# A change to a kernel

A Trainium2 kernel in raw Bass. Each change is traced through the code before it is run; then its result is given, and at the end why.

## The inputs

From the reference program:

~~~python
kernel_name = 'mk_vit_tower_d1_tok_img768_r4_afa6cb'
~~~

The reference program's inputs, by name, type and shape:

~~~text
x: float32 [8, 3, 128, 128]
L0_tok_ln_gamma: float32 [3840]
L0_tok_ln_beta: float32 [3840]
L0_tok_w: float32 [3840, 192]
L0_tok_b: float32 [192]
L0_attn_qkv_w: float32 [576, 192]
L0_attn_qkv_b: float32 [576]
L0_attn_out_w: float32 [192, 192]
L0_attn_out_b: float32 [192]
L0_ffn_router_w: float32 [8, 192]
L0_ffn_w1: float32 [8, 192, 768]
L0_ffn_b1: float32 [8, 768]
L0_ffn_w2: float32 [8, 768, 192]
L0_ffn_b2: float32 [8, 192]
~~~

## The kernel

This version passes the check below. Parts that the changes do not touch are left out, as marked.

~~~python
from contextlib import ExitStack
import concourse.bass as bass
from concourse import mybir
F32 = mybir.dt.float32
F32R = mybir.dt.float32r
U32 = mybir.dt.uint32
ALU = mybir.AluOpType
ACT = mybir.ActivationFunctionType
AX_X = mybir.AxisListType.X
P = 128
PATCH = 16
LN_EPS = 1e-5
HEADS = 12
STRIDE = 8
NEG = -1e30
def vit_tower(nc, x, tok_gamma, tok_beta, tok_w, tok_b, qkv_w, qkv_b, out_w, out_b,
              router_w, w1, b1, w2, b2, out):
    B, C, IMG, _ = x.shape
    D = tok_w.shape[1]
    E, _, F = w1.shape
    GRID = IMG // PATCH
    S = GRID * GRID
    T = B * S
    TT = T // P
    HD = D // HEADS
    NK = S // STRIDE
    SHIFTS = 5
    FEAT = SHIFTS * C * PATCH * PATCH
    QR = PATCH // 2
    REM = D - P
    FC = F // P
    SPAN = 3 * D + D + E
    OUT0, ROUT0 = 3 * D, 4 * D
    WROWS = 96
    HALO = 112
    NX = 8
    LMH = 2 * D + 2
    HIGH0 = D + 2
    STAGE = 2 * F + FC * D
    assert (D, HD, S, T, E, F) == (192, 16, 64, 512, 8, 768)
    with ExitStack() as ctx:
        def sb(name, shape, dt=F32):
            return ctx.enter_context(nc.sbuf_tensor(name, shape, dt))
        def sem(name):
            return ctx.enter_context(nc.semaphore(name))
        ps = ctx.enter_context(nc.psum_tensor("ps", [P, 8, 512], F32))
# ... lines 47 to 61 left out
        mask = sb("mask", [P, NK + 2])
# ... lines 63 to 66 left out
        mask_x = sb("mask_x", [P, 2, HEADS, NK + 2])
# ... lines 68 to 83 left out
        xh = big_r[:, 0:NX * T].rearrange("p (k t) -> p k t", k=NX)
# ... lines 85 to 108 left out
        wat = sb("wat", [P, 3, SPAN], F32R)
# ... lines 110 to 119 left out
        n1 = n2 = norm[:, :].rearrange("p (t n) -> p t n", t=TT)
        tiles = [a.rearrange("p (w q x) -> p w q x", w=GRID, q=QR)
                 for a in (stage0[:, 0:TT * 2 * P], stage0[:, TT * 2 * P:2 * TT * 2 * P], norm[:, :])]
        nt = sb("nt", [P, 4, T], F32R)
        G, TG = 2, 2 * P
# ... lines 125 to 128 left out
        PROWS = HEADS * (NK + 2)
# ... lines 130 to 134 left out
        b2_rows = sq[:, 0:2].rearrange("p a b t -> p (a b t)")[:, 0:E * D]
        kbd_b = sq[:, 2, 0, 0:B * 4 * NK].rearrange("p (i g k) -> p i g k", i=G, g=4)
        NS = NK + 2
# ... lines 138 to 149 left out
        NG = 4
# ... lines 151 to 176 left out
        s_wdup, s_watps, s_wathi, s_watlo = (sem(n) for n in ("s_wdup", "s_watps", "s_wathi", "s_watlo"))
# ... lines 178 to 181 left out
        s_bn, s_mv, s_ve, s_rs, s_n, s_ndup = (sem(n) for n in ("s_bn", "s_mv", "s_ve", "s_rs", "s_n", "s_ndup"))
        s_nt, s_nhi, s_nlo = (sem(n) for n in ("s_nt", "s_nhi", "s_nlo"))
        s_qt, s_qtsb, s_kt, s_kbd = (sem(n) for n in ("s_qt", "s_qtsb", "s_kt", "s_kbd"))
        s_vps, s_vbd, s_tok, s_vtok = (sem(n) for n in ("s_vps", "s_vbd", "s_tok", "s_vtok"))
        s_mask, s_maskx, s_prod, s_nearps, s_nearsb, s_sps, s_mx, s_sub, s_exp, s_rden = (
            sem(n) for n in ("s_mask", "s_maskx", "s_prod", "s_nearps", "s_nearsb", "s_sps", "s_mx", "s_sub", "s_exp", "s_rden"))
        s_ptps, s_pt, s_pv, s_nvp, s_nv, s_pvn, s_ao, s_aodup = (
            sem(n) for n in ("s_ptps", "s_pt", "s_pv", "s_nvp", "s_nv", "s_pvn", "s_ao", "s_aodup"))
        s_vbias, s_row, s_at, s_ahi, s_alo, s_op, s_h2 = (
            sem(n) for n in ("s_vbias", "s_row", "s_at", "s_ahi", "s_alo", "s_op", "s_h2"))
# ... lines 192 to 194 left out
        d_b2, s_b2add = (sem(n) for n in ("d_b2", "s_b2add"))
# ... lines 196 to 200 left out
        XB = [1, 2, 3, 4, 5, 6]
        HB = [1, 2, 7, 3]
        HB_OF = [0, 1, None, 2]
        WB = [5, 0, 6, 5]
        EMB0, SQB, UB, BETAB = 1, 6, 0, 7
        NTB, QB, KB, VB, VRB, NB, SB = (6, 5), (2, 4), (1, 3), (6, 5), (1, 6, 3, 5), (2, 4), (0, 7)
        PTB, PVB, ATB, OB, N2B = (2, 4), (0, 7), (1, 6), (2, 4), (3, 5)
        RB, VBB, RTB = 7, 5, 6
        EARLY = 3
        LAG = 3
        HPB = [0, 1, 2, 3]
        AB = [4, 5, 6, 7]
        MERGES = [(0, c, s) for s in range(SHIFTS) for c in (0, 1)]
# ... lines 214 to 216 left out
        def merged(half, c, s=SHIFTS - 1):
            return MERGES.index((half, c, s)) + 1
        WGROUPS = [(0, 0, 4, 0), (1, 0, 4, 0), (0, 4, 4, 384), (1, 4, 4, 384)]
        XGROUPS = 2 * C
        OFF = [0, 1, -1, PATCH, -PATCH]
        def pieces(first, last):
            cut = first + (last - first) // 16 * 16
            return [(first, cut)] + [(cut, last)] * (cut < last)
        def loads_of(half, s):
            lo = half * P + OFF[s]
            return 16 * len(pieces(max(0, lo), min(2 * P, lo + P)))
        def gather_halo(k):
            px = img.rearrange("p c q (w x) -> p w c q x", x=PATCH)
            q_edge = QR - 1 if k == 0 else 0
            nc.vector.tensor_copy(halo_g[:, k, 1:GRID, 0:3 * QR].rearrange("p w (c q) -> p w c q", c=C),
                                  px[:, 0:GRID - 1, :, :, PATCH - 1]).then_inc(s_gather, 1)
            nc.vector.tensor_copy(halo_g[:, k, 0:GRID - 1, 3 * QR:6 * QR].rearrange("p w (c q) -> p w c q", c=C),
                                  px[:, 1:GRID, :, :, 0]).then_inc(s_gather, 1)
            nc.vector.tensor_copy(halo_g[:, k, :, 64:HALO].rearrange("p w (c x) -> p w c x", c=C),
                                  px[:, :, :, q_edge, :]).then_inc(s_gather, 1)
        GATHERS = 3
        def retile(copy_op, c):
            copy_op(tiles[c], img[:, c].rearrange("p q (w x) -> p w q x", x=PATCH)).then_inc(s_tile[c], 1)
        def split_low(pool, e, slot):
            split_low_w1(pool, e, slot)
            split_low_w2(pool, e, slot)
        def split_low_w1(pool, e, slot):
            st, ws = staged[slot], wsplit[slot]
            pool.wait_ge(s_w1hi, e * 2 + 1)
            nc.gpsimd.tensor_tensor(ws[:, W1L:W1L + F], st[:, 0:F], ws[:, W1H:W1H + F].bitcast(F32),
                                    ALU.subtract).then_inc(s_w1m, 1)
            pool.wait_ge(s_w1m, e + 1)
            pool.wait_ge(s_w1hi, e * 2 + 2)
            nc.gpsimd.tensor_tensor(ws[REM:P, W1R:W1R + F], st[REM:P, F:2 * F],
                                    ws[REM:P, W1R:W1R + F].bitcast(F32), ALU.subtract).then_inc(s_w1lo, 1)
            pool.wait_ge(s_w1lo, e + 1)
        def split_low_w2(pool, e, slot):
            st, ws = staged[slot], wsplit[slot]
            pool.wait_ge(s_w1lo, e + 1)
            pool.wait_ge(s_w2hi, e * 2 + 2)
            w2v = ws[:, W2S:].rearrange("p (c n) -> p c n", c=FC)
            nc.gpsimd.tensor_tensor(w2v[:, :, 0:D], st[:, 2 * F:].rearrange("p (c n) -> p c n", c=FC),
                                    w2v[:, :, D:].bitcast(F32), ALU.subtract).then_inc(s_w2lo, 1)
        def copy(o, a):
            return nc.scalar.activation(o, a, ACT.Copy)
        def split_high(slot, part):
            st, ws = staged[slot], wsplit[slot]
            if part < 2:
                to = (W1H, W1R)[part]
                copy(ws[:, to:to + F], st[:, part * F:(part + 1) * F]).then_inc(s_w1hi, 1)
            else:
                c = slice((part - 2) * FC // 2, (part - 1) * FC // 2)
                copy(ws[:, W2S:].rearrange("p (c n) -> p c n", c=FC)[:, c, D:],
                     st[:, 2 * F:].rearrange("p (c n) -> p c n", c=FC)[:, c]).then_inc(s_w2hi, 1)
        def small_dmas(sp):
            def every(ap):
                return ap.unsqueeze(0).broadcast_to([P, ap.shape[0]])
# ... lines 274 to 279 left out
            for n, (o, m) in enumerate(((0, P), (P, REM), (D, P), (D + P, REM))):
                sp.dma_start(bqk[0:m, n:n + 1], qkv_b[o:o + m].unsqueeze(1),
                             allow_slow_non_contiguous=True).then_inc(d_bqk, 16)
            for rows, n, o in ((slice(0, P), 0, 2 * D), (slice(0, REM), 1, 2 * D + P), (slice(REM, P), 1, 2 * D + P)):
                sp.dma_start(bias_v[rows, n:n + 1], qkv_b[o:o + rows.stop - rows.start].unsqueeze(1),
                             allow_slow_non_contiguous=True).then_inc(d_bqk, 16)
        SMALL_DMAS, BQK_DMAS = 4, 7
        def triple(dst, x_of, w_of, x_stationary, first=True, last=True):
            order = ((0, 0), (0, 1), (1, 0), (2, 2), (3, 2)) if x_stationary else \
                ((0, 0), (1, 0), (0, 1), (2, 2), (3, 2))
            for n, (a, b) in enumerate(order):
                lhs, rhs = (x_of(a), w_of(b)) if x_stationary else (w_of(b), x_of(a))
                mm = nc.tensor.matmul(dst, lhs, rhs, start=(first and n == 0), stop=(last and n == 4))
            return mm
        HALO_W_DMAS = 3 * C
        def load_expert(sp, e, slot):
            st = staged[slot]
            w1e, w2e = w1[bass.ds(e, 1)], w2[bass.ds(e, 1)]
            sp.dma_start(st[:, 0:F], w1e[:, 0:P, :].rearrange("o p f -> (o p) f")).then_inc(d_stage[slot], 16)
            for half in range(2):
                sp.dma_start(st[half * REM:half * REM + REM, F:2 * F],
                             w1e[:, P:D, :].rearrange("o p f -> (o p) f")).then_inc(d_stage[slot], 16)
            sp.dma_start(st[:, 2 * F:].rearrange("p (c n) -> p c n", c=FC),
                         w2e.rearrange("o (c p) n -> (o p) c n", p=P)).then_inc(d_stage[slot], 16)
        STAGE_DMAS = 4
        @block.sync
        def _(sp):
# ... lines 307 to 321 left out
            for c in range(C):
                sp.dma_start(w_halo[QR * c:QR * (c + 1)], pv[:, 0, 1, c]).then_inc(d_halo_w, 16)
                sp.dma_start(w_halo[QR * (C + c):QR * (C + c + 1)], pv[:, PATCH - 1, 2, c]).then_inc(d_halo_w, 16)
                above_below = bass.AP(tensor=tok_w.tensor, offset=(3 * C + c) * D,
                                      ap=[[SHIFTS * C * D, PATCH], [last_row * D, 2], [1, D]])
                sp.dma_start(w_halo[64 + PATCH * c:64 + PATCH * (c + 1)], above_below).then_inc(d_halo_w, 16)
            sp.dma_start(tokb_row[:], tok_b.unsqueeze(0)).then_inc(d_tokb, 16)
            small_dmas(sp)
            sp.wait_ge(s_xt, XGROUPS)
            load_expert(sp, 0, 0)
            sp.wait_ge(s_ht, 4)
            load_expert(sp, 1, 1)
            sp.wait_ge(s_sps, G)
            sp.dma_start(b2_rows, b2.rearrange("e d -> (e d)").unsqueeze(0).broadcast_to([P, E * D])).then_inc(d_b2, 16)
            sp.wait_ge(s_first_cols, 2)
            for t in range(TT):
                sp.wait_ge(s_vtok, t + 1)
                for a, z in pieces(1, P):
                    sp.dma_start(vv[a:z, t, 1], vv[a - 1:z - 1, t, 0]).then_inc(d_prev[t], 16)
            with sp.Fori(1, E // 2) as i:
                for slot in range(2):
                    sp.wait_ge(s_w1lo, i * 2 + slot - 1)
                    sp.wait_ge(s_w2lo, i * 2 + slot - 1)
                    load_expert(sp, i * 2 + slot, slot)
            for t in range(TT):
                sp.wait_ge(s_acc, E * TT + t + 1)
                sp.dma_start(out[t * 2:t * 2 + 2].rearrange("b s d -> (b s) d"),
                             acc[:, t]).then_inc(d_out, 16)
            sp.wait_ge(d_out, 16 * TT)
        @block.gpsimd
        def _(pool):
            nc.gpsimd.memset(gb_nat[:, :, 2, :], 1.0).then_inc(c_ones, 1)
            step = [0]
            def then(ins):
                step[0] += 1
                ins.then_inc(c_pool, 1)
                pool.wait_ge(c_pool, step[0])
# ... lines 359 to 369 left out
            for k in range(2):
                for first, count, base, per in ((0, QR, 0, PATCH), (C * QR, QR, 1 - PATCH, PATCH),
                                                 (64, PATCH, k * (PATCH - P), 1)):
                    to = pick[:, k, first:first + C * count].rearrange("p (c n) -> p c n", c=C)
                    nc.gpsimd.affine_select(out=to, in_=to, compare_op=ALU.not_equal, fill=1.0, base=base,
                                            pattern=[[0, C], [-per, count]], channel_multiplier=1).then_inc(c_pick, 1)
            nc.gpsimd.memset(halo_g, 0.0).then_inc(c_gath0, 1)
            then(nc.gpsimd.memset(column[:], 0.0))
# ... lines 378 to 419 left out
            then(nc.gpsimd.tensor_tensor(tri_p[:], tri[:],
                                         group8[:, :].unsqueeze(1).broadcast_to([P, NK, 8]), ALU.mult))
            then(nc.gpsimd.memset(near[:], 0.0))
            then(nc.gpsimd.affine_select(out=near[:], in_=near[:], compare_op=ALU.not_equal, fill=NEG,
                                         base=0, pattern=[[-1, 2], [-8, 16]], channel_multiplier=1))
            then(nc.gpsimd.affine_select(out=near[:, 1], in_=near[:, 1], compare_op=ALU.not_equal, fill=NEG,
                                         base=0, pattern=[[-S, 16]], channel_multiplier=1))
            for e in range(E):
                nc.gpsimd.memset(iota_e[:, e:e + 1], float(e)).then_inc(c_mask, 1)
            pool.wait_ge(s_wlo, 2 * C + 1)
            pool.wait_ge(s_beta, 1)
            nc.gpsimd.memset(vv[0:1, :, 1], 0.0).then_inc(s_first_cols, 1)
            nc.gpsimd.memset(qk_prod[:, :, 1, :, 0:1], 0.0).then_inc(s_first_cols, 1)
            split_low_w1(pool, 0, 0)
            def rstd(which, g):
                pool.wait_ge(s_ve, which * G + g + 1)
                nc.gpsimd.tensor_tensor(rs[:, which, 2 * g:2 * g + 2], ve[:, which, 2 * g:2 * g + 2],
                                        neg_half[:, 0:2], ALU.pow).then_inc(s_rs, 1)
            pool.wait_ge(c_ones, 3)
            for g in range(G):
                ts = slice(2 * g, 2 * g + 2)
                pool.wait_ge(s_stat, g + 1)
                nc.gpsimd.tensor_tensor(st4[:, 5, ts], st4[:, 4, ts], neg_half[:, ts], ALU.pow).then_inc(s_pow, 1)
                if g == 0:
                    rstd(0, 0)
            rstd(0, 1)
            pool.wait_ge(s_nlo, 1)
            split_low_w2(pool, 0, 0)
            def near_values(g):
                ts = slice(2 * g, 2 * g + 2)
                pool.wait_ge(s_exp, g + 1)
                for s in range(2):
                    nc.gpsimd.tensor_tensor(part_sum[g][:, s].rearrange("p t (g d) -> p t g d", d=HD),
                                            vv[:, ts, s].rearrange("p t (g d) -> p t g d", d=HD),
                                            pr[:, ts, :, NK + s].unsqueeze(3).broadcast_to([P, 2, HEADS, HD]),
                                            ALU.mult).then_inc(s_nvp, 1)
                pool.wait_ge(s_nvp, 2 * g + 2)
                nc.gpsimd.tensor_tensor(part_sum[g][:, 0], part_sum[g][:, 0], part_sum[g][:, 1],
                                        ALU.add).then_inc(s_nv, 1)
# ... lines 459 to 475 left out
        def _(act):
# ... lines 477 to 481 left out
            act.wait_ge(c_ones, 1)
            copy(gb[:, :, 0].rearrange("p h (k c) -> p h k c", c=C), gb_nat[:, :, :, 0:C]).then_inc(s_gb0, 1)
            for g in range(XGROUPS):
                c, wh = g // 2, g % 2
                act.wait_ge(s_xt, g + 1)
                src = ps[:, XB[g], :].rearrange("p (w y k b) -> p k b y w", w=4, k=2, b=B)
                for out_t, s_done in ((xh, s_xhi), (sq, s_xsq)):
# ... lines 489 to 492 left out
                    dst = dst.rearrange("p k (b y w) -> p k b y w", b=B, w=GRID)[:, :, :, :, 4 * wh:4 * wh + 4]
                    nc.scalar.activation(dst, src, ACT.Copy if out_t is xh else ACT.Square).then_inc(s_done, 1)
            for k in range(2):
                for wh in range(2):
                    act.wait_ge(s_ht, 2 * k + wh + 1)
                    src = ps[:, HB[2 * k + wh], :].rearrange("p (w y h b) -> p h b y w", w=4, b=B, h=2)
                    dst = x_halo[:, k].rearrange("p (b y w) -> p b y w", b=B, y=GRID)[:, :, :, 4 * wh:4 * wh + 4]
                    copy(dst[0:64], src[0:64, k]).then_inc(s_hcopy, 1)
                    to, of = ((1, 0), (0, 1))[k]
                    rows = GRID - 1
                    copy(dst[64:HALO, :, to:to + rows], src[64:HALO, 1 - k, :, of:of + rows]).then_inc(s_hcopy, 1)
            def merged_high(half, c):
                act.wait_ge(s_merge, merged(half, c))
                copy(wlmh[:, half * C + c, HIGH0:], w_sum[:, half, c]).then_inc(s_whi, 1)
            def small_high(n):
                rem, _, _, col = WGROUPS[n]
                act.wait_ge(s_watps, n + 1)
                width = 384 if col == 0 else SPAN - 384
                copy(wat[:, 2 if rem else 0, col:col + width], ps[:, WB[n], 0:width]).then_inc(s_wathi, 1)
            act.wait_ge(s_m, 1)
            copy(wlmh[:, 0:2 * C, D:D + 2].rearrange("p (h c) k -> p h c k", h=2),
                 mcol[:, :, :].unsqueeze(2).broadcast_to([P, 2, C, 2])).then_inc(s_mw, 1)
            act.wait_ge(c_ones, 3)
            copy(wlmh[0:HALO, 2 * C:NX, D:D + 2],
                 ones_f[0:HALO, 0:4].rearrange("p (k n) -> p k n", k=2)).then_inc(s_mw, 1)
            act.wait_ge(s_hcopy, 8)
            act.wait_ge(s_hedge, 2)
            copy(xh[0:HALO, 2 * C:NX], x_halo[0:HALO]).then_inc(s_hhi, 1)
            merged_high(0, 0)
            merged_high(0, 1)
# ... lines 523 to 527 left out
            act.wait_ge(s_merge, MERGES.index("halo 1") + 1)
            copy(wlmh[0:HALO, 2 * C:NX, HIGH0:], wm_halo[0:HALO]).then_inc(s_whi, 1)
            nc.scalar.activation(sq_halo[0:HALO], x_halo[0:HALO], ACT.Square).then_inc(s_hsq, 1)
            act.wait_ge(d_small, 16 * SMALL_DMAS)
            copy(wraw[:, 0:8, D:], wraw[:, 0:8, P:D]).then_inc(s_wdup, 1)
            copy(wraw[0:E, 8, D:], wraw[0:E, 8, P:D]).then_inc(s_wdup, 1)
            act.wait_ge(s_beta, 1)
            copy(beta_part, ps[:, BETAB, 0:D]).then_inc(s_betapart, 1)
            merged_high(1, 0)
            merged_high(1, 1)
            act.wait_ge(s_sumsq, 1)
            copy(sq_part, ps[:, SQB, :]).then_inc(s_sqpart, 1)
            small_high(0)
            merged_high(1, 2)
            small_high(1)
            act.wait_ge(s_beta, 2)
            copy(u_bias[:], ps[:, BETAB, 0:2 * D].rearrange("p (k n) -> p k n", k=2)).then_inc(s_bias, 1)
            nc.scalar.activation(st4[:, 1], ps[:, BETAB, 400:400 + 2 * TT:2], ACT.Copy,
                                 scale=1.0 / FEAT).then_inc(s_meansq, 1)
            small_high(2)
            act.wait_ge(d_stage[0], 16 * STAGE_DMAS)
            split_high(0, 0)
            split_high(0, 1)
            small_high(3)
            copy(b1t[:], ps[:, WB[3], 400:400 + E * FC]).then_inc(s_wathi, 1)
            split_high(0, 2)
            split_high(0, 3)
            act.wait_ge(s_mask, 2)
            copy(mask_x[:], mask[:, :].unsqueeze(1).unsqueeze(1).broadcast_to([P, 2, HEADS, NS])).then_inc(s_maskx, 1)
            def high_parts(g, ps_ready, banks, dst, done):
                act.wait_ge(ps_ready, g + 1)
                copy(dst[:, 0:4:2, g * TG:(g + 1) * TG],
                     ps[:, banks[g], :].rearrange("p (k t) -> p k t", k=2)).then_inc(done, 1)
            def transposed_q(g):
                cols = slice(g * TG, (g + 1) * TG)
                act.wait_ge(s_qt, g + 1)
                nc.scalar.activation(qt[:, 0, cols], ps[:, QB[g], 0:TG], ACT.Identity,
                                     bias=bqk[:, 0:1]).then_inc(s_qtsb, 1)
                nc.scalar.activation(qt[0:REM, 1, cols], ps[0:REM, QB[g], TG:2 * TG], ACT.Identity,
                                     bias=bqk[0:REM, 1:2]).then_inc(s_qtsb, 1)
            def values(g):
                act.wait_ge(s_tok, 2 * g + 2)
                copy(vv[:, 2 * g:2 * g + 2, 0], ps[:, VB[g], 0:2 * D].rearrange("p (t n) -> p t n", t=2)).then_inc(s_vtok, 2)
            def near_rows(g):
                act.wait_ge(s_nearps, g + 1)
                copy(near_t[:, g], ps[:, NB[g], 0:TG]).then_inc(s_nearsb, 1)
            def exponentials(g):
                act.wait_ge(s_sub, g + 1)
                nc.scalar.activation(pr[:, 2 * g:2 * g + 2], sc[:, 2 * g:2 * g + 2], ACT.Exp,
                                     scale=float(HD) ** -0.5).then_inc(s_exp, 1)
            def transposed_p(g):
                act.wait_ge(s_ptps, g + 1)
                copy(ptsb[:, g * TG:(g + 1) * TG], ps[0:PROWS, PTB[g], 0:TG]).then_inc(s_pt, 1)
            def last_columns_again(which, g, dst):
                for t in (2 * g, 2 * g + 1):
                    act.wait_ge(s_n, which * TT + t + 1)
                    copy(dst[:, t, D:], dst[:, t, P:D]).then_inc(s_ndup, 1)
            last_columns_again(0, 0, n1)
            high_parts(0, s_nt, NTB, nt, s_nhi)
            act.wait_ge(d_bqk, 16 * BQK_DMAS)
            transposed_q(0)
            last_columns_again(0, 1, n1)
            values(0)
            high_parts(1, s_nt, NTB, nt, s_nhi)
            near_rows(0)
            transposed_q(1)
            exponentials(0)
            near_rows(1)
            transposed_p(0)
            values(1)
            exponentials(1)
            transposed_p(1)
            act.wait_ge(s_emb, G)
            act.wait_ge(d_stage[1], 16 * STAGE_DMAS)
            split_high(1, 0)
            for g in range(G):
                act.wait_ge(s_ao, g + 1)
                copy(ao[:, 2 * g:2 * g + 2, D:], ao[:, 2 * g:2 * g + 2, P:D]).then_inc(s_aodup, 1)
                high_parts(g, s_at, ATB, aot, s_ahi)
            nc.scalar.activation(table_in[:], neg_half[:, 0:1], ACT.Gelu)
# ... lines 608 to 613 left out
            def pair(i, last, first=False):
                for j in range(2 * FC):
# ... lines 616 to 619 left out
                    act.wait_ge(s_gelu, k + 1)
                    copy(g_hi[:, j % NG], gf[:, j % NG]).then_inc(s_ghi, 1)
                    if last and slot == 1 or first and slot == 0:
                        continue
# ... lines 624 to 632 left out
        def _(pe):
            pe.wait_ge(c_pool, 2)
            def shift(n):
                return band[:, BAND0 + n:BAND0 + n + P]
# ... lines 637 to 672 left out
            def rows(ch):
                return slice(0, P if ch < 2 * C else HALO)
            ORDER = (0, 1, 2, 6, 7, 3, 4, 5)
            def embed(ch, t):
                tok = slice(t * P, (t + 1) * P)
                nc.tensor.matmul(ps[:, EMB0 + t, 0:LMH], xh[rows(ch), ch, tok], wlmh[rows(ch), ch, :],
                                 start=(ch == ORDER[0]), stop=False)
                return nc.tensor.matmul(ps[:, EMB0 + t, D:LMH], xl[rows(ch), ch, tok], wlmh[rows(ch), ch, D:],
                                        start=False, stop=(ch == ORDER[-1]))
            n_beta = [0]
            BETAS = 2 * C * SHIFTS + 3
            def beta_product(columns, rows_of_w):
                n = n_beta[0]
                n_beta[0] += 1
                tile = slice(n % 4 * 32, n % 4 * 32 + 2)
                return nc.tensor.matmul(ps[tile, BETAB, 0:D], columns, rows_of_w, start=False, stop=(n >= BETAS - 4))
            def small_transposes(n):
                rem, r0, nr, _ = WGROUPS[n]
                for r in range(nr):
                    mm = nc.tensor.transpose(ps[:, WB[n], r * WROWS:(r + 1) * WROWS],
                                             wraw[:, r0 + r, rem * P:(rem + 1) * P], ident[0:WROWS, 0:WROWS])
                if r0:
                    mm = nc.tensor.transpose(ps[:, WB[n], 384:384 + E], wraw[0:E, 8, rem * P:(rem + 1) * P],
                                             ident[0:E, 0:E])
                if n == 3:
                    mm = nc.tensor.transpose(ps[:, WB[n], 400:400 + E * FC], b1raw[:], ident[0:E * FC, 0:E * FC])
                mm.then_inc(s_watps, 1)
            def beta_products(half):
                for s in range(SHIFTS):
                    pe.wait_ge(d_wsh[half][s], loads_of(half, s))
                    for c in range(C):
                        beta_product(gb[:, half, s, c:C + c + 1:C], wsh[:, s, half, c * D:(c + 1) * D])
# ... lines 705 to 750 left out
            def last_chunk(c):
                pe.wait_ge(s_wlo, C + 2 + c)
                for t in range(TT):
                    mm = embed(C + c, t)
                    if c == C - 1 and t % 2:
                        mm.then_inc(s_emb, 1)
# ... lines 757 to 764 left out
            last_chunk(2)
            pe.wait_ge(s_watlo, 1)
            small_transposes(3)
            def transposes(g, src, ready, count, banks, done, again=None):
                for r in range(2):
                    for n in range(2):
                        t = 2 * g + n
                        if r == 0:
                            pe.wait_ge(ready, count(t))
                        elif again:
                            pe.wait_ge(again, count(t))
                        mm = nc.tensor.transpose(ps[:, banks[g], r * TG + n * P:r * TG + (n + 1) * P],
                                                 src[:, t, r * P:(r + 1) * P], ident)
                mm.then_inc(done, 1)
            def nx(cols):
                return lambda a: nt[:, a, cols]
            def wx_(cols):
                return lambda b: wat[:, b, cols]
            def transposed_q(g):
                cols = slice(g * TG, (g + 1) * TG)
                triple(ps[:, QB[g], 0:TG], nx(cols), wx_(slice(0, P)), False)
                triple(ps[0:REM, QB[g], TG:2 * TG], nx(cols), wx_(slice(P, D)), False).then_inc(s_qt, 1)
            def transposed_k(g):
                cols = slice(g * TG, (g + 1) * TG)
                triple(ps[:, KB[g], 0:TG], nx(cols), wx_(slice(D, D + P)), False)
                triple(ps[0:REM, KB[g], TG:2 * TG], nx(cols), wx_(slice(D + P, 2 * D)), False).then_inc(s_kt, 1)
            def values(t):
                own = slice(t * P, (t + 1) * P)
                triple(ps[:, VB[t // 2], t % 2 * D:(t % 2 + 1) * D], nx(own), wx_(slice(2 * D, 3 * D)), True).then_inc(s_tok, 1)
            def repeated_v(t):
                pe.wait_ge(s_vtok, t // 2 * 2 + 2)
                pe.wait_ge(s_prod, t // 2 * 4 + 4)
                for n in range(2):
                    mm = nc.tensor.matmul(ps[0:PROWS, VRB[t], n * D:(n + 1) * D],
                                          sel[:, n].rearrange("p g s -> p (g s)"), vv[:, t, 0], start=True, stop=True)
                mm.then_inc(s_vps, 1)
            def masks(g):
                pe.wait_ge(s_maskx, 1)
                nc.tensor.matmul(ps[:, SB[g], 0:2 * HEADS * NS], ident, mask_x[:, :].rearrange("p t g s -> p (t g s)"),
                                 start=True, stop=False)
            def scores_of(g):
                return ps[:, SB[g], 0:2 * HEADS * NS].rearrange("p (t g s) -> p t g s", t=2, s=NS)
            def strided_scores(g):
                pe.wait_ge(s_qtsb, 2 * g + 2)
                pe.wait_ge(s_kbd, 2 * g + 2)
                for n, (m, kbd, heads) in enumerate(((P, kbd_a, slice(0, 8)), (REM, kbd_b, slice(8, HEADS)))):
                    for b in range(4 * g, 4 * g + 4):
                        rows = slice(b % 2 * S, (b % 2 + 1) * S)
                        nc.tensor.matmul(scores_of(g)[rows, b // 2 % 2, heads, 0:NK], qt[0:m, n, b * S:(b + 1) * S],
                                         kbd[0:m, g, :, b % 4 * NK:(b % 4 + 1) * NK], start=False, stop=False)
            def near_by_heads(g):
                pe.wait_ge(s_qtsb, 2 * g + 2)
                pe.wait_ge(s_prod, 4 * g + 4)
                for n, m in enumerate((P, REM)):
                    for s in range(2):
                        q = 2 * n + s
                        mm = nc.tensor.matmul(ps[32 * q:32 * q + 32, NB[g], 0:TG], head_of_row[0:m, :],
                                              qk_prod[0:m, g, s, n], start=True, stop=True)
                mm.then_inc(s_nearps, 1)
            def near_scores(g):
                pe.wait_ge(s_nearsb, g + 1)
                for t in range(2):
                    mm = nc.tensor.matmul(scores_of(g)[:, t].rearrange("p g s -> p (g s)"),
                                          near_t[:, g, t * P:(t + 1) * P], place[:, :].rearrange("p g s -> p (g s)"),
                                          start=False, stop=(t == 1))
                mm.then_inc(s_sps, 1)
            def keep_busy(count):
                for _ in range(count):
                    nc.tensor.matmul(ps[:, N2B[1], :], wat[:, 0, 0:P], wat[:, 0, 0:512], start=True, stop=True)
            def transposed_p(g):
                pe.wait_ge(s_exp, g + 1)
                for n in range(2):
                    mm = nc.tensor.transpose(ps[0:PROWS, PTB[g], n * P:(n + 1) * P],
                                             pr[:, 2 * g + n].rearrange("p g s -> p (g s)"), ident)
                mm.then_inc(s_ptps, 1)
            def strided_values(g):
                pe.wait_ge(s_vbd, 2 * g + 2)
                pe.wait_ge(s_pt, g + 1)
                for b in range(4 * g, 4 * g + 4):
                    n = b // 2 % 2
                    mm = nc.tensor.matmul(ps[b % 2 * S:(b % 2 + 1) * S, PVB[g], n * D:(n + 1) * D],
                                          ptsb[:, b * S:(b + 1) * S], vbd[0:PROWS, b], start=True, stop=True)
                mm.then_inc(s_pv, 1)
            def constant_rows(g):
                pe.wait_ge(s_pt, g + 1)
                nc.tensor.matmul(ps[:, OB[g], 0:2 * D], ones_f[0:1, :],
                                 const_row[0:1, :].unsqueeze(1).broadcast_to([1, 2, D]), start=True, stop=False)
            def projection(g):
                pe.wait_ge(s_ahi, g + 1)
                pe.wait_ge(s_alo, g + 1)
                for n in range(2):
                    tok = slice((2 * g + n) * P, (2 * g + n + 1) * P)
                    mm = triple(ps[:, OB[g], n * D:(n + 1) * D], lambda a: aot[:, a, tok],
                                wx_(slice(OUT0, OUT0 + D)), True, first=False, last=(n == 1))
                mm.then_inc(s_op, 1)
            pe.wait_ge(s_meansq, 1)
            pe.wait_ge(s_watlo, 2)
            pe.wait_ge(s_bias, 1)
            masks(0)
            masks(1)
            transposes(0, n1, s_n, lambda t: t + 1, NTB, s_nt, s_ndup)
            pe.wait_ge(s_watlo, 4)
            pe.wait_ge(s_wathi, 5)
            pe.wait_ge(d_bqk, 16 * BQK_DMAS)
            for n, (col, part) in enumerate(((0, 0), (0, 1), (1, 2))):
                mm = nc.tensor.matmul(ps[:, VBB, 0:D], bias_v[:, col:col + 1].broadcast_to([P, P]),
                                      wat[:, part, OUT0:OUT0 + D].bitcast(F32), start=(n == 0), stop=(n == 2))
            mm.then_inc(s_vbias, 1)
            pe.wait_ge(s_t2, 2)
            pe.wait_ge(s_nhi, 1)
            pe.wait_ge(s_nlo, 1)
            transposed_q(0)
            transposed_k(0)
            values(0)
            values(1)
            pe.wait_ge(s_row, 1)
            transposes(1, n1, s_n, lambda t: t + 1, NTB, s_nt, s_ndup)
            strided_scores(0)
            near_by_heads(0)
            pe.wait_ge(s_t2, TT)
            pe.wait_ge(s_nhi, 2)
            pe.wait_ge(s_nlo, 2)
            transposed_q(1)
            near_scores(0)
            transposed_k(1)
            repeated_v(0)
            repeated_v(1)
            strided_scores(1)
            near_by_heads(1)
            transposed_p(0)
            values(2)
            values(3)
            near_scores(1)
            strided_values(0)
            repeated_v(2)
            repeated_v(3)
            constant_rows(0)
            transposed_p(1)
            transposes(0, ao, s_ao, lambda t: t // 2 + 1, ATB, s_at, s_aodup)
            strided_values(1)
            constant_rows(1)
            projection(0)
            pe.wait_ge(s_vbd, TT)
            keep_busy(3)
            transposes(1, ao, s_ao, lambda t: t // 2 + 1, ATB, s_at, s_aodup)
            keep_busy(3)
            projection(1)
            keep_busy(3)
            offs = (W1H, W1L, W1R)
            def layer1(i, j):
                ws = wsplit[j // FC]
                c0 = (j % FC) * P
                if j % FC == 0:
                    pe.wait_ge(s_w1m, i * 2 + j // FC + 1)
                    pe.wait_ge(s_w1lo, i * 2 + j // FC + 1)
                triple(ps[:, HPB[j % 4], :], lambda a: n2t[:, a, :],
                       lambda b: ws[:, offs[b] + c0:offs[b] + c0 + P], False).then_inc(s_mm1, 1)
            def layer2(i, j):
                f, slot = j % FC, j // FC
# ... lines 924 to 992 left out
        def _(dve):
            def tt(o, a, b, op):
                return nc.vector.tensor_tensor(o, a, b, op)
# ... lines 996 to 999 left out
            def link(ins):
                n_chain[0] += 1
                ins.then_inc(s_dve, 1)
                dve.wait_ge(s_dve, n_chain[0])
# ... lines 1004 to 1007 left out
            def low_pixels(g):
                c, wh = g // 2, g % 2
                dve.wait_ge(s_xt, g + 1)
                src = ps[:, XB[g], :].rearrange("p (w y k b) -> p k b y w", w=4, k=2, b=B)
                def part(tensor):
                    return tensor[:, c:2 * C:C, :].rearrange("p k (b y w) -> p k b y w", b=B, w=GRID)[
                        :, :, :, :, 4 * wh:4 * wh + 4]
                dve.wait_ge(s_xsq, g + 1)
                dve.wait_ge(s_xhi, g + 1)
                tt(part(xl), src, part(xh).bitcast(F32), ALU.subtract).then_inc(s_xlo, 1)
            low_pixels(0)
            dve.wait_ge(d_img[2], 16)
# ... lines 1020 to 1055 left out
            def merge_halo(k):
                nc.vector.tensor_scalar(wm_halo[0:HALO, k], w_halo[0:HALO, k], gb_halo[0:HALO, k, 0:1],
                                        None, ALU.mult).then_inc(s_merge, 1)
            def low_weights(n, ch, source, rows):
                dve.wait_ge(s_whi, n)
                tt(wlmh[rows, ch, 0:D], source, wlmh[rows, ch, HIGH0:].bitcast(F32), ALU.subtract).then_inc(s_wlo, 1)
# ... lines 1062 to 1067 left out
            tt(picked[0:HALO], ps[0:HALO, UB, 0:60].rearrange("p (k j n) -> p k j n", k=2, j=2),
               column[0:HALO].unsqueeze(2).broadcast_to([HALO, 2, 2, SHIFTS * C]), ALU.mult).then_inc(s_picked, 1)
            merge(0, 2, 1)
            dve.wait_ge(s_picked, 1)
# ... lines 1072 to 1095 left out
            dve.wait_ge(c_mask, E)
            nc.vector.tensor_reduce(mask[:, 0:NK], tri_p[:], AX_X, ALU.add).then_inc(s_mask, 1)
            nc.vector.tensor_reduce(mask[:, NK:], near[:], AX_X, ALU.min).then_inc(s_mask, 1)
            low_weights(7, C + 2, w_sum[:, 1, 2], slice(0, P))
            def small_low_parts(groups):
                for n in groups:
                    rem, _, _, col = WGROUPS[n]
                    width = 384 if col == 0 else SPAN - 384
                    dve.wait_ge(s_wathi, n + 1 + (n == 3))
                    rows = slice(REM, P) if rem else slice(0, P)
                    tt(wat[rows, 2 if rem else 1, col:col + width], ps[rows, WB[n], 0:width],
                       wat[rows, 2 if rem else 0, col:col + width].bitcast(F32), ALU.subtract).then_inc(s_watlo, 1)
            small_low_parts((0, 1, 2))
            def patch_statistics(g):
                ts = slice(2 * g, 2 * g + 2)
                dve.wait_ge(s_emb, g + 1)
                link(nc.vector.tensor_scalar(st4[:, 0, ts].unsqueeze(2), ps[:, EMB0 + 2 * g:EMB0 + 2 * g + 2, D:D + 1],
                                             -1.0 / FEAT, None, ALU.mult))
                dve.wait_ge(s_meansq, 1)
                link(tt(st4[:, 2, ts], st4[:, 0, ts], st4[:, 0, ts], ALU.mult))
                link(tt(st4[:, 3, ts], st4[:, 1, ts], st4[:, 2, ts], ALU.subtract))
                nc.vector.tensor_scalar(st4[:, 4, ts], st4[:, 3, ts], LN_EPS, None, ALU.add).then_inc(s_stat, 1)
            def less_mean(g):
                for t in (2 * g, 2 * g + 1):
                    nc.vector.scalar_tensor_tensor(out=t_a[:, t], in0=u_sum, scalar=st4[:, 0, t:t + 1],
                                                   in1=ps[:, EMB0 + t, HIGH0:LMH], op0=ALU.mult,
                                                   op1=ALU.add).then_inc(s_t1, 1)
                for t in (2 * g, 2 * g + 1):
                    dve.wait_ge(s_t1, t + 1)
                    tt(t_a[:, t], t_a[:, t], ps[:, EMB0 + t, 0:D], ALU.add).then_inc(s_t2, 1)
            def embedding(g):
                dve.wait_ge(s_pow, g + 1)
                for t in (2 * g, 2 * g + 1):
                    dve.wait_ge(s_t2, t + 1)
                    nc.vector.scalar_tensor_tensor(out=h[:, t], in0=t_a[:, t], scalar=st4[:, 5, t:t + 1],
                                                   in1=bias_row, op0=ALU.mult, op1=ALU.add).then_inc(s_h, 1)
            def statistics(which, g, src, ready, count):
                for t in (2 * g, 2 * g + 1):
                    dve.wait_ge(ready, count(t))
                    nc.vector.bn_stats(bn[:, which, t], src[:, t]).then_inc(s_bn, 1)
                for t in (2 * g, 2 * g + 1):
                    dve.wait_ge(s_bn, which * TT + t + 1)
                    nc.vector.bn_aggr(mv[:, which, t], bn[:, which, t]).then_inc(s_mv, 1)
                dve.wait_ge(s_mv, which * TT + 2 * g + 2)
                nc.vector.tensor_scalar(ve[:, which, 2 * g:2 * g + 2].unsqueeze(2), mv[:, which, 2 * g:2 * g + 2, 1:2],
                                        LN_EPS, None, ALU.add).then_inc(s_ve, 1)
            def normalised(which, g, src, dst):
                dve.wait_ge(s_rs, which * G + g + 1)
                for t in (2 * g, 2 * g + 1):
                    nc.vector.tensor_scalar(dst[:, t, 0:D], src[:, t], mv[:, which, t, 0:1],
                                            rs[:, which, t:t + 1], ALU.subtract, ALU.mult).then_inc(s_n, 1)
            def low_parts(g, hi_ready, banks, dst, done):
                dve.wait_ge(hi_ready, g + 1)
                cols = slice(g * TG, (g + 1) * TG)
                tt(dst[:, 1:4:2, cols], ps[:, banks[g], :].rearrange("p (k t) -> p k t", k=2),
                   dst[:, 0:4:2, cols].bitcast(F32), ALU.subtract).then_inc(done, 1)
            def key_blocks(g):
                dve.wait_ge(d_bqk, 16 * BQK_DMAS)
                dve.wait_ge(s_kt, g + 1)
                for kbd, m, n, gs_ in ((kbd_a, P, 0, 8), (kbd_b, REM, 1, 4)):
                    keys = ps[0:m, KB[g], n * TG:(n + 1) * TG:STRIDE]
                    nc.vector.scalar_tensor_tensor(
                        out=kbd[0:m, g], in0=keys.unsqueeze(1).broadcast_to([m, gs_, 4 * NK]),
                        scalar=bqk[0:m, 2 + n:3 + n],
                        in1=head_of_row[0:m, 0:gs_].unsqueeze(2).broadcast_to([m, gs_, 4 * NK]),
                        op0=ALU.add, op1=ALU.mult).then_inc(s_kbd, 1)
# ... lines 1162 to 1164 left out
            embedding(0)
            statistics(0, 0, h, s_h, lambda t: t + 1)
            patch_statistics(1)
            normalised(0, 0, h, n1)
            small_low_parts((3,))
            less_mean(1)
            low_parts(0, s_nhi, NTB, nt, s_nlo)
            embedding(1)
            statistics(0, 1, h, s_h, lambda t: t + 1)
            dve.wait_ge(d_rows, 16)
            dve.wait_ge(s_vbias, 1)
            tt(const_row[:], ps[:, VBB, 0:D], outb_row[:], ALU.add).then_inc(s_row, 1)
            key_blocks(0)
            normalised(0, 1, h, n1)
            def near_products(g):
                dve.wait_ge(s_first_cols, 2)
                dve.wait_ge(s_qtsb, 2 * g + 2)
                for n, m in enumerate((P, REM)):
                    for s in range(2):
                        nc.vector.scalar_tensor_tensor(
                            out=qk_prod[0:m, g, s, n, s:TG], in0=ps[0:m, KB[g], n * TG:(n + 1) * TG - s],
                            scalar=bqk[0:m, 2 + n:3 + n], in1=qt[0:m, n, g * TG + s:(g + 1) * TG],
                            op0=ALU.add, op1=ALU.mult).then_inc(s_prod, 1)
            def v_blocks(n):
                dve.wait_ge(s_vps, n + 1)
                tt(vbd[0:PROWS, 2 * n:2 * n + 2].rearrange("p b (g d) -> p b g d", d=HD),
                   ps[0:PROWS, VRB[n], 0:2 * D].rearrange("p (b g d) -> p b g d", b=2, d=HD),
                   head_of_key[0:PROWS, :].unsqueeze(1).unsqueeze(3).broadcast_to([PROWS, 2, HEADS, HD]),
                   ALU.mult).then_inc(s_vbd, 1)
            def scores(g):
                ts = slice(2 * g, 2 * g + 2)
                dve.wait_ge(s_sps, g + 1)
                from_pe = ps[:, SB[g], 0:2 * HEADS * NS].rearrange("p (t g s) -> p t g s", t=2, s=NS)
                nc.vector.tensor_reduce(mx[:, ts], from_pe, AX_X, ALU.max).then_inc(s_mx, 1)
                dve.wait_ge(s_mx, g + 1)
                tt(sc[:, ts], from_pe, mx[:, ts].unsqueeze(3).broadcast_to([P, 2, HEADS, NS]),
                   ALU.subtract).then_inc(s_sub, 1)
            def denominators(g):
                ts = slice(2 * g, 2 * g + 2)
                dve.wait_ge(s_exp, g + 1)
                link(nc.vector.tensor_reduce(den[:, ts], pr[:, ts], AX_X, ALU.add))
                nc.vector.reciprocal(rden[:, ts], den[:, ts]).then_inc(s_rden, 1)
            def outputs(g):
                ts = slice(2 * g, 2 * g + 2)
                acc_g = part_sum[g]
                dve.wait_ge(s_pv, g + 1)
                dve.wait_ge(s_nv, g + 1)
                tt(acc_g[:, 1], acc_g[:, 0], ps[:, PVB[g], 0:2 * D].rearrange("p (t n) -> p t n", t=2),
                   ALU.add).then_inc(s_pvn, 1)
                dve.wait_ge(s_pvn, g + 1)
                dve.wait_ge(s_rden, g + 1)
                tt(ao[:, ts, 0:D].rearrange("p t (g d) -> p t g d", d=HD),
                   acc_g[:, 1].rearrange("p t (g d) -> p t g d", d=HD),
                   rden[:, ts].unsqueeze(3).broadcast_to([P, 2, HEADS, HD]), ALU.mult).then_inc(s_ao, 1)
            near_products(0)
            low_parts(1, s_nhi, NTB, nt, s_nlo)
# ... lines 1221 to 1233 left out
            def residual(g):
                dve.wait_ge(s_op, g + 1)
                ts = slice(2 * g, 2 * g + 2)
                tt(h2[:, ts], h[:, ts], ps[:, OB[g], 0:2 * D].rearrange("p (t n) -> p t n", t=2),
                   ALU.add).then_inc(s_h2, 1)
                statistics(1, g, h2, s_h2, lambda t: t // 2 + 1)
# ... lines 1240 to 1246 left out
            def two_largest():
                dve.wait_ge(s_rt, 1)
                nc.vector.tensor_copy(lg[:, :, :], ps[:, RTB, 0:TT * E].rearrange("p (t e) -> p t e", t=TT))\
                    .then_inc(s_acc, TT)
                dve.wait_ge(s_acc, TT)
                for t in range(TT):
                    nc.vector.max(top[:, t], lg[:, t]).then_inc(s_gtop, 1)
                dve.wait_ge(s_gtop, TT)
                tt(gs[:, 0], top[:, :, 1], top[:, :, 0], ALU.subtract).then_inc(s_gsub, 1)
            def their_experts():
                for t in range(TT):
                    nc.vector.max_index(topi[:, t], top[:, t], lg[:, t]).then_inc(s_gidx, 1)
                dve.wait_ge(s_gidx, TT)
                link(nc.vector.tensor_copy(topf[:], topi[:]))
                iota3 = iota_e[:, :].unsqueeze(1).broadcast_to([P, TT, E])
                for n in range(2):
                    link(tt(oh[:, n], iota3, topf[:, :, n:n + 1].broadcast_to([P, TT, E]), ALU.is_equal))
            def gate_values():
                dve.wait_ge(s_gexp, 1)
                link(nc.vector.tensor_scalar(gs[:, 0], gs[:, 1], 1.0, None, ALU.add))
                link(nc.vector.reciprocal(gs[:, 2], gs[:, 0]))
                link(tt(gs[:, 3], gs[:, 1], gs[:, 2], ALU.mult))
                for n in range(2):
                    link(tt(oh[:, n], oh[:, n], gs[:, 2 + n].unsqueeze(2).broadcast_to([P, TT, E]), ALU.mult))
                tt(gates[:], oh[:, 0], oh[:, 1], ALU.add).then_inc(s_gate, 1)
                dve.wait_ge(s_gate, 1)
            def add_bias(e, t):
                if t == 0:
                    dve.wait_ge(d_b2, 16)
                dve.wait_ge(s_acc, e * TT + t + 1)
                nc.vector.scalar_tensor_tensor(out=acc[:, t], in0=b2_rows[:, bass.ds(e * D, D)],
                                               scalar=gates[:, t, bass.ds(e, 1)], in1=acc[:, t],
                                               op0=ALU.mult, op1=ALU.add).then_inc(s_b2add, 1)
            def low_hidden(i, j):
                dve.wait_ge(s_ghi, i * (2 * FC) + j + 1)
                tt(g_lo[:, j % NG], gf[:, j % NG], g_hi[:, j % NG].bitcast(F32), ALU.subtract).then_inc(s_glo, 1)
            def add_last_expert():
                e = E - 1
                for t in range(TT):
                    dve.wait_ge(s_b2add, e * TT + t + 1)
                    dve.wait_ge(s_mm2, e * (FC * TT) + (FC - 2) * TT + 2 * t + 2)
                    nc.vector.scalar_tensor_tensor(out=acc[:, t], in0=ps[:, AB[t], 0:D],
                                                   scalar=gates[:, t, e:e + 1], in1=acc[:, t],
                                                   op0=ALU.mult, op1=ALU.add).then_inc(s_acc, 1)
# ... lines 1291 to 1329 left out
_INS = ["x", "L0_tok_ln_gamma", "L0_tok_ln_beta", "L0_tok_w", "L0_tok_b", "L0_attn_qkv_w", "L0_attn_qkv_b",
        "L0_attn_out_w", "L0_attn_out_b", "L0_ffn_router_w", "L0_ffn_w1", "L0_ffn_b1", "L0_ffn_w2", "L0_ffn_b2"]
def kernel(**inputs):
# ... lines 1333 to 1337 left out
    for name in _INS:
        a = np.ascontiguousarray(inputs[name])
        arrays[f"in_{name}"] = a
        args.append(nc.dram_tensor(f"in_{name}", a.shape, mybir.dt.from_np(a.dtype), kind="ExternalInput").ap())
# ... lines 1342 to 1344 left out
    out = nc.dram_tensor("out", (b, s, d), F32, kind="ExternalOutput").ap()
# ... lines 1346 to 1349 left out
~~~

## The check

Each version is built for the chip and then run in the instruction-level simulator with its race detector on. The run must end, and the outputs must be finite and agree with the reference within bounds. A version can fail by a data race, a semaphore race, a deadlock, NaN or inf, wrong values, a read of memory that it has not written, or a refusal by the build. The simulator fills memory that was never written with NaN and refuses most reads of bytes that still belong to an earlier tile. The race detector takes semaphore waits and drains, with what follows from them, as order. Queue order serves between TensorE's matmuls and transposes, except in the row-tile case below; on another engine it does not order a compute instruction's write after an earlier compute instruction's read, whatever the distance. It also counts as data races, when nothing orders them, two engines on one PSUM bank and 32-partition quadrant, reads included; two matmuls from different row tiles of one tiling mode into one bank and quadrant; and two Pool instructions in which different Q7 cores both read or both write the same 16 partitions, the cores being counted from each operand's start partition. A wait on an engine's compute instruction covers its earlier compute instructions. Most reads of SBUF or PSUM bytes last written under another tensor's name are refused, padding included.

## Change 1, to the kernel above

~~~diff
--- before.py
+++ after.py
@@ -331,13 +331,13 @@
             load_expert(sp, 0, 0)
             sp.wait_ge(s_ht, 4)
             load_expert(sp, 1, 1)
-            sp.wait_ge(s_sps, G)
-            sp.dma_start(b2_rows, b2.rearrange("e d -> (e d)").unsqueeze(0).broadcast_to([P, E * D])).then_inc(d_b2, 16)
             sp.wait_ge(s_first_cols, 2)
             for t in range(TT):
                 sp.wait_ge(s_vtok, t + 1)
                 for a, z in pieces(1, P):
                     sp.dma_start(vv[a:z, t, 1], vv[a - 1:z - 1, t, 0]).then_inc(d_prev[t], 16)
+            sp.wait_ge(s_sps, G)
+            sp.dma_start(b2_rows, b2.rearrange("e d -> (e d)").unsqueeze(0).broadcast_to([P, E * D])).then_inc(d_b2, 16)
             with sp.Fori(1, E // 2) as i:
                 for slot in range(2):
                     sp.wait_ge(s_w1lo, i * 2 + slot - 1)
@@ -430,7 +430,6 @@
             pool.wait_ge(s_beta, 1)
             nc.gpsimd.memset(vv[0:1, :, 1], 0.0).then_inc(s_first_cols, 1)
             nc.gpsimd.memset(qk_prod[:, :, 1, :, 0:1], 0.0).then_inc(s_first_cols, 1)
-            split_low_w1(pool, 0, 0)
             def rstd(which, g):
                 pool.wait_ge(s_ve, which * G + g + 1)
                 nc.gpsimd.tensor_tensor(rs[:, which, 2 * g:2 * g + 2], ve[:, which, 2 * g:2 * g + 2],
@@ -443,7 +442,7 @@
                 if g == 0:
                     rstd(0, 0)
             rstd(0, 1)
-            pool.wait_ge(s_nlo, 1)
+            split_low_w1(pool, 0, 0)
             split_low_w2(pool, 0, 0)
             def near_values(g):
                 ts = slice(2 * g, 2 * g + 2)
@@ -545,6 +544,8 @@
             nc.scalar.activation(st4[:, 1], ps[:, BETAB, 400:400 + 2 * TT:2], ACT.Copy,
                                  scale=1.0 / FEAT).then_inc(s_meansq, 1)
             small_high(2)
+            act.wait_ge(s_mask, 2)
+            copy(mask_x[:], mask[:, :].unsqueeze(1).unsqueeze(1).broadcast_to([P, 2, HEADS, NS])).then_inc(s_maskx, 1)
             act.wait_ge(d_stage[0], 16 * STAGE_DMAS)
             split_high(0, 0)
             split_high(0, 1)
@@ -552,8 +553,6 @@
             copy(b1t[:], ps[:, WB[3], 400:400 + E * FC]).then_inc(s_wathi, 1)
             split_high(0, 2)
             split_high(0, 3)
-            act.wait_ge(s_mask, 2)
-            copy(mask_x[:], mask[:, :].unsqueeze(1).unsqueeze(1).broadcast_to([P, 2, HEADS, NS])).then_inc(s_maskx, 1)
             def high_parts(g, ps_ready, banks, dst, done):
                 act.wait_ge(ps_ready, g + 1)
                 copy(dst[:, 0:4:2, g * TG:(g + 1) * TG],
@@ -587,8 +586,8 @@
             act.wait_ge(d_bqk, 16 * BQK_DMAS)
             transposed_q(0)
             last_columns_again(0, 1, n1)
+            high_parts(1, s_nt, NTB, nt, s_nhi)
             values(0)
-            high_parts(1, s_nt, NTB, nt, s_nhi)
             near_rows(0)
             transposed_q(1)
             exponentials(0)
@@ -828,9 +827,9 @@
                                           near_t[:, g, t * P:(t + 1) * P], place[:, :].rearrange("p g s -> p (g s)"),
                                           start=False, stop=(t == 1))
                 mm.then_inc(s_sps, 1)
-            def keep_busy(count):
+            def keep_busy(count, bank=N2B[1]):
                 for _ in range(count):
-                    nc.tensor.matmul(ps[:, N2B[1], :], wat[:, 0, 0:P], wat[:, 0, 0:512], start=True, stop=True)
+                    nc.tensor.matmul(ps[:, bank, :], wat[:, 0, 0:P], wat[:, 0, 0:512], start=True, stop=True)
             def transposed_p(g):
                 pe.wait_ge(s_exp, g + 1)
                 for n in range(2):
@@ -860,8 +859,12 @@
             pe.wait_ge(s_meansq, 1)
             pe.wait_ge(s_watlo, 2)
             pe.wait_ge(s_bias, 1)
+            for _ in range(6):
+                nc.tensor.matmul(ps[:, SB[0], :], xh[:, 0, 0:P], xh[:, 0, :], start=True, stop=True)
             masks(0)
             masks(1)
+            for _ in range(2):
+                nc.tensor.matmul(ps[:, NTB[0], :], xh[:, 0, 0:P], xh[:, 0, :], start=True, stop=True)
             transposes(0, n1, s_n, lambda t: t + 1, NTB, s_nt, s_ndup)
             pe.wait_ge(s_watlo, 4)
             pe.wait_ge(s_wathi, 5)
@@ -875,10 +878,10 @@
             pe.wait_ge(s_nlo, 1)
             transposed_q(0)
             transposed_k(0)
+            pe.wait_ge(s_row, 1)
+            transposes(1, n1, s_n, lambda t: t + 1, NTB, s_nt, s_ndup)
             values(0)
             values(1)
-            pe.wait_ge(s_row, 1)
-            transposes(1, n1, s_n, lambda t: t + 1, NTB, s_nt, s_ndup)
             strided_scores(0)
             near_by_heads(0)
             pe.wait_ge(s_t2, TT)
@@ -898,14 +901,13 @@
             strided_values(0)
             repeated_v(2)
             repeated_v(3)
+            transposed_p(1)
             constant_rows(0)
-            transposed_p(1)
             transposes(0, ao, s_ao, lambda t: t // 2 + 1, ATB, s_at, s_aodup)
             strided_values(1)
             constant_rows(1)
             projection(0)
             pe.wait_ge(s_vbd, TT)
-            keep_busy(3)
             transposes(1, ao, s_ao, lambda t: t // 2 + 1, ATB, s_at, s_aodup)
             keep_busy(3)
             projection(1)
@@ -1174,8 +1176,8 @@
             dve.wait_ge(d_rows, 16)
             dve.wait_ge(s_vbias, 1)
             tt(const_row[:], ps[:, VBB, 0:D], outb_row[:], ALU.add).then_inc(s_row, 1)
+            normalised(0, 1, h, n1)
             key_blocks(0)
-            normalised(0, 1, h, n1)
             def near_products(g):
                 dve.wait_ge(s_first_cols, 2)
                 dve.wait_ge(s_qtsb, 2 * g + 2)
~~~

### Trace

1. Hunks in order.
   - Sync: the `b2_rows` DMA (in `sq[:, 0:2]`) and its `s_sps` wait move below the `d_prev` DMAs.
   - Pool: `split_low_w1(pool, 0, 0)` moves below `rstd(0, 1)`; the wait on `s_nlo` goes.
   - ACT: the `mask_x` copy with `s_maskx` moves to just after `small_high(2)`; `high_parts(1)` goes before `values(0)`.
   - PE: `keep_busy` gains `bank`. Six matmuls on `xh` go to bank SB[0]=0 before `masks`, and two go to bank NTB[0]=6 after them. `transposes(1)` moves before `values(0)`, `transposed_p(1)` before `constant_rows(0)`, and one `keep_busy(3)` goes.
   - DVE: `normalised(0, 1)` moves before `key_blocks(0)`.

2. Sync. The DMA loop waits `s_vtok` t+1: `values(0)` raises it to 2, `values(1)` to 4. `values(1)` on ACT needs `s_tok` 4, and nothing on that path needs `d_b2`, first waited for in `add_bias`. `b2_rows` keeps its wait `s_sps` G, so the last reads of `kbd_b` and other uses of `sq` are ordered as before. No cycle in the printed lines.

3. Pool. `split_low_w1` waits `s_w1hi` 1, then 2, and `split_low_w2` waits `s_w2hi` 2; ACT supplies these in `split_high(0, 0..3)`. Do those ACT steps need Pool's rstd? `small_high(3)` needs `s_watps` 4, so PE must reach `small_transposes(3)`, which needs `s_watlo` 1 and the embeds. No circle. The dropped `s_nlo` wait: whether it also guarded an alias of `wsplit[0]` depends on left-out allocations. The printed wait on `s_w2hi` 2 still follows `s_watps` 4, which is after `last_chunk(2)` on PE.

4. ACT mask copy. `s_mask` 2 comes from the DVE reductions placed before `small_low_parts((0, 1, 2))`. ACT has already passed `small_high(2)`, so DVE can reach its group 2 on `s_wathi` 3. No deadlock. What `s_maskx` 1 now proves: ACT done through `small_high(2)`, DVE done through the mask reductions, nothing later.

5. PE, bank 0. Earlier printed users are UB=0 and WB[1]=0. ACT's `small_high(1)` read precedes `s_meansq`; DVE's group 1 read is covered by `s_watlo` 2. Both waits stand before the six matmuls. `masks(0)` then starts with `start=True` over its 240 columns, and the Trainium skill's PSUM page says that clears the bits of the whole bank, so stale products are overwritten there. Bank 0 closes.

6. PE, bank 6. WB = [5, 0, 6, 5], so group 2 sits in bank 6, columns 0:392. Readers are ACT `small_high(2)` and, on DVE, `small_low_parts` with n=2: `dve.wait_ge(s_wathi, 3)`, then `tt(wat[rows, 1, 384:776], ps[rows, 6, 0:392], ...)` with `s_watlo` going to 3. Is this read done before `nc.tensor.matmul(ps[:, NTB[0], :], ...)`? PE's printed waits so far on DVE and ACT are `s_wlo` 7, `s_watlo` 1, `s_meansq` 1, `s_watlo` 2, `s_bias` 1 and `s_maskx` 1. `s_watlo` 2 covers groups 0 and 1 only. `s_wlo` 7 and `s_maskx` come before group 2 in DVE's order, by step 4. `s_meansq` and `s_bias` are ACT increments before `small_high(2)`. None reaches the group 2 subtraction.

7. Did anything order it before? The first former bank 6 write here was `transposes(0, n1, s_n, ...)`, whose `pe.wait_ge(s_n, 1)` depends on `normalised(0, 0)`, after group 2 in DVE's program. The two new matmuls stand ahead of that wait. So PE's write and DVE's read of bank 6, all quadrants, are unordered. The PSUM page describes this pairing as a collision and asks for a semaphore guard by bank and quadrant. If PE won, the low part of `wat` would also be wrong.

8. The `xh` reads. ACT `split_high(0, 0)` may run at the same time. Whether `wsplit[0]` lies in `big_r` is left out, so this stays open.

9. Reordered `transposes(1)`: it needs `s_n` 3 and 4 and `s_ndup`. DVE now issues `normalised(0, 1)` before `key_blocks(0)`, and ACT issues `last_columns_again(0, 1)` after `transposed_q(0)`, which PE has already fed. `high_parts(1)` before `values(0)` needs `s_nt` 2, and PE now produces it before `s_tok`. Bank 5 (NTB[1], VBB) is guarded by `s_row` 1, bank 5 group 3 by `s_watlo` 4. No cycle.

10. `transposed_p(1)` writes bank 4 after `s_exp` 2; `constant_rows(0)` writes bank 2 after `s_pt` 1. The move swaps different banks. Dropping a `keep_busy(3)` leaves bank 5 untouched until the next.

11. Weighing: step 6 is a missing order on every schedule as the detector counts it, and is met before the later hunks. Step 8 would be the same class. Deadlock and refusal found no support. The forecast is a data race on PSUM bank 6 between PE's filler matmuls and DVE's group 2 low-part read.

Verdict before the run: it fails with a data race (chance of passing: 5 in 100).

### Result

The version failed with a data race.

~~~text
PsumBankConflict: PSUM bank conflict (core 0): PE WRITE(ps) and the earlier DVE READ(ps) both use PSUM bank 6, partitions 0-31, and nothing orders them: the earlier instruction is DVE instruction #69 and engine PE is only synchronized with DVE instructions through #68.
Prior Instruction I-1929 : DVE TensorTensor wait:S[s_wathi]>=3 out=[dt.float32r@wat_set+1160:[[2328, 128], [1, 392]]] in=[dt.float32@ps_set+3072:[[4096, 128], [1, 392]], dt.float32@wat_set+384:[[2328, 128], [1, 392]]] op=AluOpType.subtract  update:S[s_watlo]++1
Current Instruction I-1048 :  PE Matmult out=[dt.float32@ps_set+3072:[[4096, 128], [1, 512]]] in=[dt.float32r@big_r_set:[[8192, 128], [1, 512]], dt.float32r@big_r_set:[[8192, 128], [1, 128]]] start_tensor_calc=True stop_tensor_calc=True tile_size=(128, 128) tile_position=(0, 0) 
~~~

## Trying a fix

Step 6 found this fault. DVE #69, which waits `s_wathi` 3, is its group 2 subtraction from bank 6; PE is synchronized only through #68, group 1, by `s_watlo` 2. The filler loop on `NTB[0]` needs `s_watlo` 3, whose increment also follows the ACT read.

~~~diff
--- before.py
+++ after.py
@@ -864,4 +864,5 @@
             masks(0)
             masks(1)
+            pe.wait_ge(s_watlo, 3)
             for _ in range(2):
                 nc.tensor.matmul(ps[:, NTB[0], :], xh[:, 0, 0:P], xh[:, 0, :], start=True, stop=True)
~~~

`s_watlo` 3 follows the group 2 subtraction, which itself waited for ACT's `small_high(2)`, so both bank 6 readers precede the fillers. PE has issued the group 2 transposes by then, and `small_low_parts((0, 1, 2))` needs nothing from the later PE code, so no deadlock is expected. The remaining risk is step 8: a left-out tensor in `big_r` may be rewritten while the fillers read `xh`. The printed reorderings otherwise look guarded. Chance of passing: 75 in 100.

The patched version passed the check.

The run confirms the cause: with `pe.wait_ge(s_watlo, 3)` the conflict is gone and no other fault shows. The patched version was not run on a chip. The patch cures the fault. It gives up only the overlap of the two fillers with the group 2 subtraction. Moving them before `masks(0)` into bank `SB[0]` would be another place to mend. The forecast's group 2 transposes rest on a left-out call. No run tested the other hunks alone.

## Why change 1 failed

The deciding rule is that two engines need an order on one PSUM bank and quadrant, reads included. It comes from the check and the message, and the Trainium skill's PSUM page agrees. By that page, an overlap on a chip raises `PSUM_COLLISION` and can corrupt the read. Before the change, the next printed PE write to bank 6 was in `transposes(0, n1, s_n, ...)`, and its `pe.wait_ge(s_n, 1)` put that write after the group 2 subtraction, through `normalised(0, 0)`. The new fillers stand ahead of that wait. How often the timing meets on a chip is not run.

The trace in hindsight. The forecast was right. Steps 6 and 7 decided it, and both hold. Step 8 left open whether `wsplit[0]` overlaps the `xh` reads, since the allocation is left out. The patched version keeps those fillers and passes, so the check found no race there; that says nothing of a chip. Step 3's doubt about the dropped `s_nlo` wait also rested on left-out allocations, and the pass settles it likewise for the check only.

To carry over. When filler matmuls are placed ahead of a bank's first guarded write, find every earlier read or write of that bank and quadrant by another engine. Check that a wait PE has already passed follows the last of them on each engine, directly or through another engine; a lower count of the same semaphore does not.
